# A change to a kernel

A Trainium2 kernel in raw Bass. Each change is traced through the code before it is run; then its result is given, and at the end why.

## The inputs

The reference program's inputs, by name, type and shape:

~~~text
r_dense: float32 [2048, 13]
r_sparse: int32 [2048, 26]
L0_rec_tables: float32 [26, 1250, 32]
L0_rec_lin_sparse_w: float32 [26, 1250]
L0_rec_lin_dense_w: float32 [13]
L0_rec_conv1_w: float32 [128, 676]
L0_rec_conv1_b: float32 [128]
L0_rec_conv2_w: float32 [128, 1664]
L0_rec_conv2_b: float32 [128]
L0_rec_cin_w: float32 [128, 1]
L0_rec_cin_b: float32 [1]
L0_rec_W1: float32 [845, 1024]
L0_rec_b1: float32 [1024]
L0_rec_W2: float32 [1024, 512]
L0_rec_b2: float32 [512]
L0_rec_W3: float32 [512, 256]
L0_rec_b3: float32 [256]
L0_rec_deep_w: float32 [256, 1]
L0_rec_deep_b: float32 [1]
L0_rec_bias: float32 [1]
~~~

## The kernel

This version passes the check below.

~~~python
from contextlib import ExitStack
import numpy as np
import concourse.bass as bass
from concourse import mybir
F32 = mybir.dt.float32
BF16 = mybir.dt.bfloat16
I32 = mybir.dt.int32
ALU = mybir.AluOpType
ACT = mybir.ActivationFunctionType
AX_X = mybir.AxisListType.X
P = 128
B, M, V, D, ND = 2048, 26, 1250, 32, 13
ROW = D + 1
TILES = B // P
STEP_D = 8
STEPS = D // STEP_D
COLS = STEP_D * P
CHUNK = 512
H = 64
PARTS = 3
PM = PARTS * M
PAIRS = M // 2
K1 = 3
F1N, F2N, F3N = 1024, 512, 256
KD = 7
DEEP_ROWS = M * ROW + ND
LAST_E = M * ROW - (KD - 1) * P
LAST_K = LAST_E + ND
GROUPS = B // CHUNK
HP_SLOTS = 4
UNITS = [0, 1, 2, 3, 4, "A", 5, ("K", 0), 6, ("K", 1), 7, ("K", 2), 8, 9, 10, 11, 12]
UNITS_LAST = list(range(PAIRS))
N_UNITS = len(UNITS)
N_PRODUCTS = PAIRS + K1
POS_A = UNITS.index("A")
PROLOGUE_UNITS = 1 + K1
def pair_rows():
    rows = [(k, p) for k in range(K1) for p in range(P)]
    free = {h: [r for r in rows if r[1] % M == h] for h in range(M)}
    second = {}
    for h in range(M):
        for gap in range(M // 2 + 1):
            m = (h + gap) % M
            if gap == M // 2 and h > m:
                continue
            own, other = (h, m) if free[h] else (m, h)
            second[free[own].pop(0)] = other
    assert len(second) == M * (M + 1) // 2
    return second
def is_product(unit):
    return unit != "A"
def products_before(units, pos):
    return sum(is_product(u) for u in units[:pos])
def build(nc, table, sparse, dense_t, lin_dense, pair_a, pair_b, w2rows, conv1_b, conv2_b, cin_w,
          scalars, W1, b1, W2, b2, W3, b3, deep_w, sel_first, sel_second, sel_pair, ident_b, ident_f,
          out):
    with ExitStack() as ctx:
        def sb(name, shape, dt=F32):
            return ctx.enter_context(nc.sbuf_tensor(name, shape, dt))
        def pb(name, shape, dt=F32):
            return ctx.enter_context(nc.psum_tensor(name, shape, dt))
        def sem(name):
            return ctx.enter_context(nc.semaphore(name))
        raw_idx = sb("raw_idx", [P, TILES, M], I32)
        field_base = sb("field_base", [P, TILES, M], I32)
        wrapped = sb("wrapped", [P, TILES, M])
        idx_all = sb("idx_all", [P, TILES, M], I32)
        idx_stage = sb("idx_stage", [P, M], I32)
        idb = sb("idb", [P, P], BF16)
        idf = sb("idf", [P, P])
        selA = sb("selA", [PM, P], BF16)
        selK = sb("selK", [PM, K1, P], BF16)
        selJ = sb("selJ", [PM, PAIRS, P], BF16)
        w1a = sb("w1a", [P, K1, P])
        w1b = sb("w1b", [P, K1, P])
        w1s = sb("w1s", [P, K1, P])
        w2s = sb("w2s", [P, PAIRS, H])
        bias1 = sb("bias1", [P, 1])
        bias2 = sb("bias2", [P, 1])
        wd1 = sb("wd1", [P, KD, F1N])
        wd2 = sb("wd2", [P, F1N // P, F2N])
        wd3 = sb("wd3", [P, F2N // P, F3N])
        bd1 = sb("bd1", [P, F1N // P])
        bd2 = sb("bd2", [P, F2N // P])
        bd3 = sb("bd3", [P, F3N // P])
        wdo = sb("wdo", [P, F3N // P])
        cw1 = sb("cw1", [H + ND, 1])
        cw2 = sb("cw2", [P, 1])
        sc3 = sb("sc3", [P, 3])
        bias_out = sb("bias_out", [P, 1])
        emb = sb("emb", [P, M, ROW])
        rem = sb("rem", [P, M, D])
        parts = sb("parts", [P, D, PM], BF16)
        deep_t = sb("deep_t", [P, KD, B])
        x0t = [sb(f"x0t{i}", [PM, COLS], BF16) for i in range(2)]
        first_both = sb("first_both", [P, 2, COLS])
        first = [first_both[:, i, :] for i in range(2)]
        xk_both = sb("xk_both", [P, 2, COLS])
        xk = [xk_both[:, i, :] for i in range(2)]
        r1_both = sb("r1_both", [P, 2, COLS])
        r1 = [r1_both[0:H, i, :] for i in range(2)]
        r2 = [sb(f"r2_{i}", [P, CHUNK]) for i in range(2)]
        hp_all = sb("hp_all", [P, HP_SLOTS, COLS])
        hp = [hp_all[:, i, :] for i in range(HP_SLOTS)]
        sum1 = sb("sum1", [H + ND, B])
        sum2 = sb("sum2", [P, B])
        tmp1 = sb("tmp1", [H, P])
        tmp2 = sb("tmp2", [P, P])
        lin_sum = sb("lin_sum", [P, TILES])
        h1 = hp_all[:, :, :].rearrange("p s (a n) -> p (s a) n", n=CHUNK)
        h2 = xk_both[:, :, :].rearrange("p s (a n) -> p (s a) n", n=CHUNK)
        h3 = [both[:, :, :].rearrange("p s n -> p (s n)") for both in (first_both, r1_both)]
        orow = r2[0][:, :]
        bc = [pb(f"bc{i}", [P, COLS]) for i in range(2)]
        xn = pb("xn", [P, COLS])
        y2 = pb("y2", [P, CHUNK])
        tr = pb("tr", [P, CHUNK])
        tr_b = tr[:, :].bitcast(BF16)
        idx_loaded = sem("idx_loaded")
        sel_loaded = sem("sel_loaded")
        w1_loaded = sem("w1_loaded")
        w2_loaded = sem("w2_loaded")
        deep_loaded = sem("deep_loaded")
        end_loaded = sem("end_loaded")
        iota_done = sem("iota_done")
        idx_step = sem("idx_step")
        w1_summed = sem("w1_summed")
        bias_summed = sem("bias_summed")
        idx_staged = sem("idx_staged")
        pool_held = sem("pool_held")
        gathered = sem("gathered")
        split = sem("split")
        lin_done = sem("lin_done")
        x0t_turned = sem("x0t_turned")
        x0t_copied = sem("x0t_copied")
        deep_turned = sem("deep_turned")
        deep_copied = sem("deep_copied")
        spread = sem("spread")
        first_copied = sem("first_copied")
        multiplied = sem("multiplied")
        contracted = sem("contracted")
        xn_read = sem("xn_read")
        y2_read = sem("y2_read")
        r1_reduced = sem("r1_reduced")
        r1_added = sem("r1_added")
        r2_reduced = sem("r2_reduced")
        r2_added = sem("r2_added")
        acc_ready = sem("acc_ready")
        act_done = sem("act_done")
        out_ready = sem("out_ready")
        row_ready = sem("row_ready")
        stored = sem("stored")
        def spread_by(s, pos):
            return s * N_UNITS + (PROLOGUE_UNITS + pos + 1)
        def product_by(s, pos, units=UNITS):
            return s * N_PRODUCTS + (K1 + products_before(units, pos + 1))
        def products_through(s):
            return s * N_PRODUCTS + K1
        SPLITS = 4
        GATHERED = 16 * M
        def over_tiles(eng, tile):
            tile(0, True, False)
            with eng.Fori(1, TILES - 1) as t:
                tile(t, False, False)
            tile(TILES - 1, False, True)
        block = ctx.enter_context(nc.Block())
        @block.sync
        def _(sp):
            sp.dma_start(raw_idx[:, :, :], sparse.rearrange("(t p) m -> p t m", p=P)).then_inc(idx_loaded, 16)
            for dst, src in ((idb[:, :], ident_b), (selA[:, :], sel_first),
                             (selK[:, :, :], sel_second), (selJ[:, :, :], sel_pair)):
                sp.dma_start(dst, src).then_inc(sel_loaded, 16)
            for dst, src in ((w1a[:, :, :], pair_a), (w1b[:, :, :], pair_b),
                             (bias1[:, :], conv1_b.rearrange("(p o) -> p o", o=1))):
                sp.dma_start(dst, src).then_inc(w1_loaded, 16)
            sp.dma_start(w2s[:, :, :], w2rows).then_inc(w2_loaded, 16)
            for c in range(2):
                sp.dma_start(bias2[H * c:H * c + H, :], conv2_b[H:2 * H].rearrange("(p o) -> p o", o=1)).then_inc(w2_loaded, 16)
            for dst, src in ((idf[:, :], ident_f),
                             (deep_t[LAST_E:LAST_K, KD - 1, :], dense_t),
                             (wd1[:, 0:KD - 1, :], W1[0:(KD - 1) * P, :].rearrange("(k p) n -> p k n", p=P)),
                             (wd1[0:LAST_K, KD - 1, :], W1[(KD - 1) * P:DEEP_ROWS, :]),
                             (wd2[:, :, :], W2.rearrange("(k p) n -> p k n", p=P)),
                             (wd3[:, :, :], W3.rearrange("(k p) n -> p k n", p=P)),
                             (bd1[:, :], b1),
                             (bd2[:, :], b2),
                             (bd3[:, :], b3)):
                sp.dma_start(dst, src).then_inc(deep_loaded, 16)
            for dst, src in ((wdo[:, :], deep_w),
                             (cw1[0:H, :], cin_w[0:H, :]), (cw2[0:H, :], cin_w[H:2 * H, :]),
                             (cw2[H:P, :], cin_w[H:2 * H, :]),
                             (cw1[H:H + ND, :], lin_dense.rearrange("(p o) -> p o", o=1)),
                             (sum1[H:H + ND, :], dense_t), (sc3[:, :], scalars)):
                sp.dma_start(dst, src).then_inc(end_loaded, 16)
            sp.wait_ge(row_ready, GROUPS)
            sp.dma_start(out.rearrange("(g n) -> g n", n=CHUNK),
                         orow[0:32 * (GROUPS - 1) + 1:32, :]).then_inc(stored, 16)
            sp.wait_ge(stored, 16)
        SEL_LOADED, W1_LOADED, W2_LOADED, DEEP_LOADED, END_LOADED = 64, 48, 48, 144, 112
        @block.gpsimd
        def _(pool):
            nc.gpsimd.iota(field_base[:, :, :], [[0, TILES], [V, M]], base=0, channel_multiplier=0).then_inc(iota_done, 1)
            def hold():
                pool.sem_inc(pool_held, 1)
            def gather(t):
                hold()
                nc.gpsimd.tensor_copy(idx_stage[:, :], idx_all[:, bass.ds(t, 1), :].rearrange("p a m -> p (a m)")).then_inc(idx_staged, 1)
                pool.wait_ge(idx_staged, t + 1)
                hold()
                for m in range(M):
                    nc.gpsimd.indirect_dma_start(
                        out=emb[:, m, :], out_offset=None, in_=table,
                        in_offset=bass.IndirectOffsetOnAxis(ap=idx_stage[:, m:m + 1], axis=0)).then_inc(gathered, 16)
            def split_parts(t):
                def part(i):
                    return parts[:, :, i * M:(i + 1) * M].rearrange("p d m -> p m d")
                pool.wait_ge(gathered, t * GATHERED + GATHERED)
                hold()
                nc.gpsimd.tensor_copy(part(0), emb[:, :, 0:D]).then_inc(split, 1)
                pool.wait_ge(split, t * SPLITS + 1)
                nc.gpsimd.tensor_tensor(rem[:, :, :], emb[:, :, 0:D], part(0), ALU.subtract).then_inc(split, 1)
                pool.wait_ge(split, t * SPLITS + 2)
                hold()
                nc.gpsimd.tensor_copy(part(1), rem[:, :, :]).then_inc(split, 1)
                pool.wait_ge(split, t * SPLITS + 3)
                nc.gpsimd.tensor_tensor(part(2), rem[:, :, :], part(1), ALU.subtract).then_inc(split, 1)
            pool.wait_ge(idx_step, 4)
            gather(0)
            split_parts(0)
            def next_tile(t):
                pool.wait_ge(split, t * SPLITS + SPLITS)
                pool.wait_ge(deep_turned, t * 2 + 2)
                pool.wait_ge(lin_done, t + 1)
                gather(t + 1)
                pool.wait_ge(x0t_turned, t * STEPS + STEPS)
                split_parts(t + 1)
            with pool.Fori(0, TILES - 1) as t:
                next_tile(t)
        @block.vector
        def _(dve):
            dve.wait_ge(idx_loaded, 16)
            nc.vector.tensor_scalar(wrapped[:, :, :], raw_idx[:, :, :], 0.0, float(V), ALU.is_lt, ALU.mult).then_inc(idx_step, 1)
            dve.wait_ge(idx_step, 1)
            nc.vector.tensor_tensor(wrapped[:, :, :], wrapped[:, :, :], raw_idx[:, :, :], ALU.add).then_inc(idx_step, 1)
            dve.wait_ge(idx_step, 2)
            nc.vector.tensor_scalar(wrapped[:, :, :], wrapped[:, :, :], 0.0, float(V - 1), ALU.max, ALU.min).then_inc(idx_step, 1)
            dve.wait_ge(idx_step, 3)
            dve.wait_ge(iota_done, 1)
            nc.vector.tensor_tensor(idx_all[:, :, :], wrapped[:, :, :], field_base[:, :, :], ALU.add).then_inc(idx_step, 1)
            dve.wait_ge(w1_loaded, W1_LOADED)
            nc.vector.tensor_tensor(w1s[:, :, :], w1a[:, :, :], w1b[:, :, :], ALU.add).then_inc(w1_summed, 1)
            dve.wait_ge(end_loaded, END_LOADED)
            nc.vector.tensor_reduce(bias_out[:, :], sc3[:, :], AX_X, ALU.add).then_inc(bias_summed, 1)
            def product(number, slot, ready, other):
                n, local = number
                dve.wait_ge(spread, ready)
                if local >= HP_SLOTS or not isinstance(n, int):
                    dve.wait_ge(contracted, n - HP_SLOTS + 1)
                nc.vector.tensor_tensor(hp[local % HP_SLOTS][:, :], bc[slot][:, :], other, ALU.mult).then_inc(multiplied, 1)
            dve.wait_ge(first_copied, 1)
            for k in range(K1):
                product((k, k), (1 + k) % 2, 2 + k, first[0][:, :])
            def reduce_r1(t, sl):
                s = t * STEPS + sl
                dve.wait_ge(xn_read, s + 1)
                if sl > 0:
                    if sl > 1 or not isinstance(t, int) or t > 0:
                        dve.wait_ge(r1_added, t * (STEPS - 1) + (sl - 1))
                    dst = tmp1[:, :]
                else:
                    dst = sum1[0:H, bass.ds(t * P, P)]
                nc.vector.tensor_reduce(dst, r1[sl % 2][:, :].rearrange("p (q b) -> p b q", b=P), AX_X, ALU.add).then_inc(r1_reduced, 1)
            def add_r1(t, sl):
                dve.wait_ge(r1_reduced, t * STEPS + (sl + 1))
                acc = sum1[0:H, bass.ds(t * P, P)]
                nc.vector.tensor_tensor(acc, acc, tmp1[:, :], ALU.add).then_inc(r1_added, 1)
            def reduce_r2(t, sl):
                s = t * STEPS + sl
                dve.wait_ge(y2_read, s + 1)
                if sl > 0:
                    if sl > 1 or not isinstance(t, int) or t > 0:
                        dve.wait_ge(r2_added, t * (STEPS - 1) + (sl - 1))
                    dst = tmp2[:, :]
                else:
                    dst = sum2[:, bass.ds(t * P, P)]
                nc.vector.tensor_reduce(dst, r2[sl % 2][:, :].rearrange("p (q b) -> p b q", b=P), AX_X, ALU.add).then_inc(r2_reduced, 1)
            def add_r2(t, sl):
                dve.wait_ge(r2_reduced, t * STEPS + (sl + 1))
                acc = sum2[:, bass.ds(t * P, P)]
                nc.vector.tensor_tensor(acc, acc, tmp2[:, :], ALU.add).then_inc(r2_added, 1)
            def tile(t, is_first, is_last):
                for sl in range(STEPS):
                    s = t * STEPS + sl
                    units = UNITS_LAST if is_last and sl == STEPS - 1 else UNITS
                    before = (t, sl - 1) if sl else (t - 1, STEPS - 1)
                    has_before = not (is_first and sl == 0)
                    dve.wait_ge(xn_read, s + 1)
                    for pos, unit in enumerate(units):
                        if unit == "A":
                            continue
                        if unit == ("K", 0):
                            dve.wait_ge(first_copied, s + 2)
                        other = xk[sl % 2] if isinstance(unit, int) else first[(sl + 1) % 2]
                        local = K1 + products_before(units, pos)
                        product((s * N_PRODUCTS + local, local + (0 if is_first and sl == 0 else HP_SLOTS)),
                                (sl + pos) % 2, spread_by(s, pos), other[:, :])
                        if pos == 1:
                            reduce_r1(t, sl)
                        if pos == 3 and sl:
                            add_r1(t, sl)
                        if pos == 6 and has_before:
                            reduce_r2(*before)
                        if pos == 8 and has_before and before[1]:
                            add_r2(*before)
                        if pos == 9 and sl == 0:
                            dve.wait_ge(gathered, t * GATHERED + GATHERED)
                            nc.vector.tensor_reduce(lin_sum[:, bass.ds(t, 1)], emb[:, :, D], AX_X, ALU.add).then_inc(lin_done, 1)
            over_tiles(dve, tile)
            reduce_r2(TILES - 1, STEPS - 1)
            add_r2(TILES - 1, STEPS - 1)
        N_ACC = (F1N + F2N + F3N) // P
        LAST_PRODUCT = product_by(TILES * STEPS - 1, PAIRS - 1, UNITS_LAST)
        @block.tensor
        def _(pe):
            def turn_x0(t, sl):
                for q in range(STEP_D):
                    last = nc.tensor.transpose(tr_b[0:PM, q * P:(q + 1) * P], parts[:, sl * STEP_D + q, :], idb[:, :])
                last.then_inc(x0t_turned, 1)
            def turn_deep(ks):
                numbers = emb[:, :, :].rearrange("p m e -> p (m e)")
                for i, k in enumerate(ks):
                    n = min(P, M * ROW - k * P)
                    last = nc.tensor.transpose(tr[0:n, i * P:(i + 1) * P], numbers[:, k * P:k * P + n], idf[:, :])
                last.then_inc(deep_turned, 1)
            def broadcast(unit, slot, sl):
                x = x0t[sl % 2] if isinstance(unit, int) else x0t[(sl + 1) % 2]
                sel = selJ[:, unit, :] if isinstance(unit, int) else selA[:, :] if unit == "A" else selK[:, unit[1], :]
                for c in range(2):
                    last = nc.tensor.matmul(bc[slot][:, c * CHUNK:(c + 1) * CHUNK], sel, x[:, c * CHUNK:(c + 1) * CHUNK],
                                            start=True, stop=True)
                last.then_inc(spread, 1)
            def contract(unit, slot):
                for c in range(2):
                    src = hp[slot][:, c * CHUNK:(c + 1) * CHUNK]
                    if isinstance(unit, int):
                        last = nc.tensor.matmul(y2[H * c:H * c + H, :], w2s[:, unit, :], src,
                                                start=(unit == 0), stop=(unit == PAIRS - 1))
                    else:
                        last = nc.tensor.matmul(xn[:, c * CHUNK:(c + 1) * CHUNK], w1s[:, unit[1], :], src,
                                                start=(unit[1] == 0), stop=(unit[1] == K1 - 1))
                last.then_inc(contracted, 1)
            pe.wait_ge(sel_loaded, SEL_LOADED)
            pe.wait_ge(split, SPLITS)
            turn_x0(0, 0)
            pe.wait_ge(x0t_copied, 1)
            broadcast("A", 0, -1)
            broadcast(("K", 0), 1, -1)
            pe.wait_ge(first_copied, 1)
            broadcast(("K", 1), 0, -1)
            pe.wait_ge(w1_summed, 1)
            for k in range(K1):
                pe.wait_ge(multiplied, k + 1)
                if k == 0:
                    broadcast(("K", 2), 1, -1)
                contract(("K", k), k % HP_SLOTS)
            pe.wait_ge(w2_loaded, W2_LOADED)
            pe.wait_ge(deep_loaded, DEEP_LOADED)
            def tile(t, is_first, is_last):
                def contract_unit(units, s, pos):
                    unit = units[pos]
                    if not is_product(unit):
                        return
                    pe.wait_ge(multiplied, product_by(s, pos, units))
                    if unit == 0 and not (isinstance(s, int) and s == 0):
                        pe.wait_ge(y2_read, s)
                    if unit == ("K", 0):
                        pe.wait_ge(xn_read, s + 1)
                    contract(unit, (K1 + products_before(units, pos)) % HP_SLOTS)
                for sl in range(STEPS):
                    s = t * STEPS + sl
                    final = is_last and sl == STEPS - 1
                    units = UNITS_LAST if final else UNITS
                    for pos, unit in enumerate(units):
                        if pos >= 2 and units[pos - 2] == "A":
                            pe.wait_ge(first_copied, s + 2)
                        elif pos >= 2:
                            pe.wait_ge(multiplied, product_by(s, pos - 2, units))
                        else:
                            pe.wait_ge(multiplied, products_through(s) + (pos - 1))
                        if pos == 0:
                            pe.wait_ge(x0t_copied, s + 1)
                        if unit == "A":
                            pe.wait_ge(x0t_copied, s + 2)
                        broadcast(unit, (sl + pos) % 2, sl)
                        if pos == 2 and not final:
                            if sl == STEPS - 1:
                                pe.wait_ge(split, t * SPLITS + 2 * SPLITS)
                                turn_x0(t + 1, 0)
                            else:
                                if sl == 1:
                                    pe.wait_ge(deep_copied, t * 2 + 2)
                                turn_x0(t, sl + 1)
                        if sl == 0 and pos == 6:
                            pe.wait_ge(gathered, t * GATHERED + GATHERED)
                            pe.wait_ge(x0t_copied, s + 2)
                            turn_deep(range(4))
                        if sl == 0 and pos == 10:
                            pe.wait_ge(deep_copied, t * 2 + 1)
                            turn_deep(range(4, KD))
                        if pos >= 2:
                            contract_unit(units, s, pos - 2)
                        elif not (is_first and sl == 0):
                            contract_unit(UNITS, s - 1, N_UNITS - 2 + pos)
                if is_last:
                    for pos in range(PAIRS - 2, PAIRS):
                        contract_unit(UNITS_LAST, TILES * STEPS - 1, pos)
            over_tiles(pe, tile)
            def deep_group(g, is_first):
                cols = bass.ds(g * CHUNK, CHUNK)
                base = g * N_ACC
                def layer(at, tiles, weights, rows, rhs, inputs):
                    for m in range(tiles):
                        a = at + m
                        if not (is_first and a < 2):
                            pe.wait_ge(act_done, base + (a - 1))
                        for k in range(rows):
                            if m == 0 and inputs is not None:
                                pe.wait_ge(act_done, base + (inputs + k + 1))
                            kp = LAST_K if inputs is None and k == rows - 1 else P
                            last = nc.tensor.matmul(bc[a % 2][:, 0:CHUNK], weights[0:kp, k, m * P:(m + 1) * P],
                                                    rhs(k, kp), start=(k == 0), stop=(k == rows - 1))
                        last.then_inc(acc_ready, 1)
                layer(0, F1N // P, wd1, KD, lambda k, kp: deep_t[0:kp, k, cols], None)
                layer(F1N // P, F2N // P, wd2, F1N // P, lambda k, kp: h1[:, k, :], 0)
                layer((F1N + F2N) // P, F3N // P, wd3, F2N // P, lambda k, kp: h2[:, k, :], F1N // P)
            pe.wait_ge(multiplied, LAST_PRODUCT)
            pe.wait_ge(deep_copied, 2 * TILES)
            deep_group(0, True)
            with pe.Fori(1, GROUPS) as g:
                deep_group(g, False)
            pe.wait_ge(end_loaded, END_LOADED)
            pe.wait_ge(xn_read, TILES * STEPS)
            pe.wait_ge(r1_reduced, TILES * STEPS)
            pe.wait_ge(r1_added, TILES * (STEPS - 1))
            pe.wait_ge(r2_added, TILES * (STEPS - 1))
            pe.wait_ge(lin_done, TILES)
            terms = [(cw1[:, :], sum1[:, :]), (cw2[:, :], sum2[:, :])]
            terms += [(wdo[:, k:k + 1], h3[k]) for k in range(F3N // P)]
            for n, (w, x) in enumerate(terms):
                if n == 2:
                    pe.wait_ge(act_done, GROUPS * N_ACC)
                for g in range(GROUPS):
                    nc.tensor.matmul(xn[32 * g:32 * g + 1, 0:CHUNK], w, x[:, g * CHUNK:(g + 1) * CHUNK],
                                     start=(n == 0), stop=False, skip_group_check=True)
            for c in range(CHUNK // P):
                for g in range(GROUPS):
                    t = g * (CHUNK // P) + c
                    last = nc.tensor.matmul(xn[32 * g:32 * g + 1, c * P:(c + 1) * P], lin_sum[:, t:t + 1], idf[:, :],
                                            start=False, stop=True, skip_group_check=True)
            last.then_inc(out_ready, 1)
        @block.scalar
        def _(act):
            act.wait_ge(w1_loaded, W1_LOADED)
            def copy_x0(s, sl):
                act.wait_ge(x0t_turned, s + 1)
                nc.scalar.activation(x0t[sl % 2][:, :], tr_b[0:PM, :], ACT.Copy).then_inc(x0t_copied, 1)
            def read_xn(slot):
                nc.scalar.activation(xk[slot][0:H, :], xn[0:H, :], ACT.Sigmoid, bias=bias1[0:H, :])
                nc.scalar.activation(xk[slot][H:P, :], xn[0:H, :], ACT.Sigmoid, bias=bias1[0:H, :])
                nc.scalar.activation(r1[slot][:, :], xn[H:P, :], ACT.Sigmoid, bias=bias1[H:P, :]).then_inc(xn_read, 1)
            def read_y2(s, slot, count, is_early):
                act.wait_ge(contracted, count)
                if not is_early:
                    act.wait_ge(r2_reduced, s - 1)
                nc.scalar.activation(r2[slot][:, :], y2[:, :], ACT.Sigmoid, bias=bias2[:, :]).then_inc(y2_read, 1)
            copy_x0(0, 0)
            act.wait_ge(spread, 1)
            nc.scalar.activation(first[0][:, :], bc[0][:, :], ACT.Copy).then_inc(first_copied, 1)
            act.wait_ge(contracted, K1)
            read_xn(0)
            act.wait_ge(w2_loaded, W2_LOADED)
            def tile(t, is_first, is_last):
                for sl in range(STEPS):
                    s = t * STEPS + sl
                    start = is_first and sl == 0
                    if not start:
                        read_y2(s - 1, (sl + 1) % 2, products_through(s), is_first and sl <= 2)
                    if is_last and sl == STEPS - 1:
                        continue
                    act.wait_ge(spread, s * N_UNITS + PROLOGUE_UNITS)
                    copy_x0(s + 1, sl + 1)
                    act.wait_ge(spread, spread_by(s, POS_A))
                    if not start:
                        act.wait_ge(multiplied, products_through(s - 1) if not (is_first and sl == 1) else K1)
                    slot = (sl + POS_A) % 2
                    nc.scalar.activation(first[(sl + 1) % 2][:, :], bc[slot][:, :], ACT.Copy).then_inc(first_copied, 1)
                    if sl == 0:
                        for half in range(2):
                            act.wait_ge(deep_turned, t * 2 + (half + 1))
                            cols = bass.ds(t * P, P)
                            if half == 0:
                                nc.scalar.activation(deep_t[:, 0:4, cols], tr[:, :].rearrange("p (k b) -> p k b", b=P),
                                                     ACT.Copy).then_inc(deep_copied, 1)
                            else:
                                nc.scalar.activation(deep_t[:, 4:6, cols], tr[:, 0:2 * P].rearrange("p (k b) -> p k b", b=P), ACT.Copy)
                                nc.scalar.activation(deep_t[0:LAST_E, 6, cols], tr[0:LAST_E, 2 * P:3 * P],
                                                     ACT.Copy).then_inc(deep_copied, 1)
                    act.wait_ge(contracted, product_by(s, UNITS.index(("K", K1 - 1))))
                    if not start:
                        act.wait_ge(multiplied, products_through(s))
                        act.wait_ge(r1_reduced, s)
                    read_xn((sl + 1) % 2)
            over_tiles(act, tile)
            read_y2(TILES * STEPS - 1, (TILES * STEPS - 1) % 2, LAST_PRODUCT, False)
            def deep_group(g):
                base = g * N_ACC
                a = 0
                for tiles, bias, dst in ((F1N // P, bd1, h1), (F2N // P, bd2, h2), (F3N // P, bd3, None)):
                    for m in range(tiles):
                        act.wait_ge(acc_ready, base + (a + 1))
                        to = dst[:, m, :] if dst is not None else h3[m][:, bass.ds(g * CHUNK, CHUNK)]
                        nc.scalar.activation(to, bc[a % 2][:, 0:CHUNK], ACT.Tanh, bias=bias[:, m:m + 1]).then_inc(act_done, 1)
                        a += 1
            act.wait_ge(deep_loaded, DEEP_LOADED)
            act.wait_ge(r1_reduced, TILES * STEPS)
            with act.Fori(0, GROUPS) as g:
                deep_group(g)
            act.wait_ge(bias_summed, 1)
            act.wait_ge(out_ready, 1)
            for g in range(GROUPS):
                r = slice(32 * g, 32 * g + 1)
                nc.scalar.activation(orow[r, :], xn[r, 0:CHUNK], ACT.Identity, bias=bias_out[r, :]).then_inc(row_ready, 1)
def kernel(r_dense, r_sparse, L0_rec_tables, L0_rec_lin_sparse_w, L0_rec_lin_dense_w, L0_rec_conv1_w,
           L0_rec_conv1_b, L0_rec_conv2_w, L0_rec_conv2_b, L0_rec_cin_w, L0_rec_cin_b, L0_rec_W1, L0_rec_b1,
           L0_rec_W2, L0_rec_b2, L0_rec_W3, L0_rec_b3, L0_rec_deep_w, L0_rec_deep_b, L0_rec_bias):
    import concourse.bacc as _bacc
    from concourse import mybir as _mybir
    from concourse.bass_utils import run_bass_kernel_spmd as _run
    f = np.asarray
    table = np.concatenate([f(L0_rec_tables).reshape(M * V, D), f(L0_rec_lin_sparse_w).reshape(M * V, 1)], axis=1)
    w1t = np.concatenate([f(L0_rec_conv1_w).T, np.zeros((1, P), np.float32)])
    row_a = np.full((P, K1), M * M)
    row_b = np.full((P, K1), M * M)
    second = pair_rows()
    for (k, p), m in second.items():
        h = p % M
        row_a[p, k] = h * M + m
        if m != h:
            row_b[p, k] = m * M + h
    w2 = f(L0_rec_conv2_w)[H:].reshape(H, H, PAIRS, 2).transpose(3, 1, 2, 0).reshape(P, PAIRS, H)
    deep1 = np.zeros((DEEP_ROWS, F1N), np.float32)
    deep1[:M * ROW].reshape(M, ROW, F1N)[:, :D] = f(L0_rec_W1)[:M * D].reshape(M, D, F1N)
    deep1[M * ROW:] = f(L0_rec_W1)[M * D:]
    bf = _mybir.dt.np(_mybir.dt.bfloat16)
    sel_first = np.zeros((PARTS, M, P), bf)
    sel_second = np.zeros((PARTS, M, K1, P), bf)
    sel_pair = np.zeros((PARTS, M, PAIRS, P), bf)
    for p in range(P):
        sel_first[:, p % M, p] = 1
        for j in range(PAIRS):
            sel_pair[:, 2 * j + p // H, j, p] = 1
    for (k, p), m in second.items():
        sel_second[:, m, k, p] = 1
    ins = {
        "table": table, "sparse": f(r_sparse), "dense_t": f(r_dense).T, "lin_dense": f(L0_rec_lin_dense_w),
        "pair_a": w1t[row_a], "pair_b": w1t[row_b], "w2rows": w2, "conv1_b": f(L0_rec_conv1_b),
        "conv2_b": f(L0_rec_conv2_b), "cin_w": f(L0_rec_cin_w),
        "scalars": np.tile(np.concatenate([f(L0_rec_cin_b), f(L0_rec_deep_b), f(L0_rec_bias)]), (P, 1)),
        "W1": deep1, "b1": f(L0_rec_b1).reshape(-1, P).T, "W2": f(L0_rec_W2), "b2": f(L0_rec_b2).reshape(-1, P).T, "W3": f(L0_rec_W3),
        "b3": f(L0_rec_b3).reshape(-1, P).T, "deep_w": f(L0_rec_deep_w).reshape(-1, P).T,
        "sel_first": sel_first.reshape(PM, P), "sel_second": sel_second.reshape(PM, K1, P),
        "sel_pair": sel_pair.reshape(PM, PAIRS, P),
        "ident_b": np.eye(P, dtype=bf), "ident_f": np.eye(P, dtype=np.float32),
    }
    nc = _bacc.Bacc("TRN2", target_bir_lowering=False, num_devices=1)
    arrays, args = {}, []
    for name, a in ins.items():
        a = np.ascontiguousarray(a)
        arrays[name] = a
        args.append(nc.dram_tensor(name, a.shape, _mybir.dt.from_np(a.dtype), kind="ExternalInput").ap())
    args.append(nc.dram_tensor("result", (B,), _mybir.dt.float32, kind="ExternalOutput").ap())
    build(nc, *args)
    r = _run(nc, [arrays], core_ids=[0])
    return r.results[0]["result"]
~~~

## The check

Each version is built for the chip and then run in the instruction-level simulator with its race detector on. The run must end, and the outputs must be finite and agree with the reference within bounds. A version can fail by a data race, a semaphore race, a deadlock, NaN or inf, wrong values, a read of memory that it has not written, or a refusal by the build. The simulator fills memory that was never written with NaN and refuses most reads of bytes that still belong to an earlier tile.

## Change 1, to the kernel above

~~~diff
--- before.py
+++ after.py
@@ -31,6 +31,10 @@
 UNITS = [0, 1, 2, 3, 4, "A", 5, ("K", 0), 6, ("K", 1), 7, ("K", 2), 8, 9, 10, 11, 12]
 UNITS_LAST = list(range(PAIRS))
 N_UNITS = len(UNITS)
+BY_DMA = [1, 3, 6, 7, 9, 11]
+N_SPREADS = N_UNITS - len(BY_DMA)
+XB_SLOTS = 3
+PER_SLOT = len(BY_DMA) // XB_SLOTS
 N_PRODUCTS = PAIRS + K1
 POS_A = UNITS.index("A")
 PROLOGUE_UNITS = 1 + K1
@@ -51,6 +55,10 @@
     return unit != "A"
 def products_before(units, pos):
     return sum(is_product(u) for u in units[:pos])
+def is_spread(unit):
+    return unit not in BY_DMA
+def spreads_before(units, pos):
+    return sum(is_spread(u) for u in units[:pos])
 def build(nc, table, sparse, dense_t, lin_dense, pair_a, pair_b, w2rows, conv1_b, conv2_b, cin_w,
           scalars, W1, b1, W2, b2, W3, b3, deep_w, sel_first, sel_second, sel_pair, ident_b, ident_f,
           out):
@@ -61,9 +69,6 @@
             return ctx.enter_context(nc.psum_tensor(name, shape, dt))
         def sem(name):
             return ctx.enter_context(nc.semaphore(name))
-        raw_idx = sb("raw_idx", [P, TILES, M], I32)
-        field_base = sb("field_base", [P, TILES, M], I32)
-        wrapped = sb("wrapped", [P, TILES, M])
         idx_all = sb("idx_all", [P, TILES, M], I32)
         idx_stage = sb("idx_stage", [P, M], I32)
         idb = sb("idb", [P, P], BF16)
@@ -71,8 +76,6 @@
         selA = sb("selA", [PM, P], BF16)
         selK = sb("selK", [PM, K1, P], BF16)
         selJ = sb("selJ", [PM, PAIRS, P], BF16)
-        w1a = sb("w1a", [P, K1, P])
-        w1b = sb("w1b", [P, K1, P])
         w1s = sb("w1s", [P, K1, P])
         w2s = sb("w2s", [P, PAIRS, H])
         bias1 = sb("bias1", [P, 1])
@@ -102,8 +105,18 @@
         r2 = [sb(f"r2_{i}", [P, CHUNK]) for i in range(2)]
         hp_all = sb("hp_all", [P, HP_SLOTS, COLS])
         hp = [hp_all[:, i, :] for i in range(HP_SLOTS)]
+        xb = [sb(f"xb{i}", [P, COLS]) for i in range(XB_SLOTS)]
+        rows = nc.dram_tensor("x0_rows", (2, M, COLS), F32, kind="Internal").ap()
         sum1 = sb("sum1", [H + ND, B])
         sum2 = sb("sum2", [P, B])
+        IDX_N = TILES * M
+        def at_start(n, first_col, shape):
+            return sum2[:, first_col:first_col + n].rearrange(shape[0], **shape[1])
+        raw_idx = at_start(IDX_N, 0, ("p (t m) -> p t m", {"m": M})).bitcast(I32)
+        field_base = at_start(IDX_N, IDX_N, ("p (t m) -> p t m", {"m": M})).bitcast(I32)
+        wrapped = at_start(IDX_N, 2 * IDX_N, ("p (t m) -> p t m", {"m": M}))
+        w1a = at_start(K1 * P, 3 * IDX_N, ("p (k o) -> p k o", {"k": K1}))
+        w1b = at_start(K1 * P, 3 * IDX_N + K1 * P, ("p (k o) -> p k o", {"k": K1}))
         tmp1 = sb("tmp1", [H, P])
         tmp2 = sb("tmp2", [P, P])
         lin_sum = sb("lin_sum", [P, TILES])
@@ -128,6 +141,7 @@
         bias_summed = sem("bias_summed")
         idx_staged = sem("idx_staged")
         pool_held = sem("pool_held")
+        sp_held = sem("sp_held")
         gathered = sem("gathered")
         split = sem("split")
         lin_done = sem("lin_done")
@@ -137,6 +151,8 @@
         deep_copied = sem("deep_copied")
         spread = sem("spread")
         first_copied = sem("first_copied")
+        rows_written = sem("rows_written")
+        filled = [sem(f"filled{i}") for i in range(XB_SLOTS)]
         multiplied = sem("multiplied")
         contracted = sem("contracted")
         xn_read = sem("xn_read")
@@ -150,8 +166,10 @@
         out_ready = sem("out_ready")
         row_ready = sem("row_ready")
         stored = sem("stored")
-        def spread_by(s, pos):
-            return s * N_UNITS + (PROLOGUE_UNITS + pos + 1)
+        def spread_by(s, pos, units=UNITS):
+            return s * N_SPREADS + (PROLOGUE_UNITS + spreads_before(units, pos + 1))
+        def bc_slot(sl, units, pos):
+            return (sl * N_SPREADS + spreads_before(units, pos)) % 2
         def product_by(s, pos, units=UNITS):
             return s * N_PRODUCTS + (K1 + products_before(units, pos + 1))
         def products_through(s):
@@ -192,6 +210,52 @@
                              (cw1[H:H + ND, :], lin_dense.rearrange("(p o) -> p o", o=1)),
                              (sum1[H:H + ND, :], dense_t), (sc3[:, :], scalars)):
                 sp.dma_start(dst, src).then_inc(end_loaded, 16)
+            def hold():
+                sp.sem_inc(sp_held, 1)
+            def write_rows(s, sl):
+                sp.wait_ge(first_copied, s + 1)
+                hold()
+                sp.dma_start(rows[sl % 2, :, :], first[sl % 2][0:M, :]).then_inc(rows_written, 16)
+            def fill(s, sl, n, is_first):
+                u, slot = BY_DMA[n], n % XB_SLOTS
+                if n == 0:
+                    sp.wait_ge(rows_written, s * 16 + 16)
+                    hold()
+                before = BY_DMA[n - XB_SLOTS]
+                if n >= XB_SLOTS:
+                    sp.wait_ge(multiplied, product_by(s, UNITS.index(before)))
+                    hold()
+                elif not is_first:
+                    sp.wait_ge(multiplied, product_by(s - 1, UNITS.index(before)))
+                    hold()
+                sp.dma_start(xb[slot][:, :], rows[sl % 2, 2 * u:2 * u + 2, :].unsqueeze(1).to_broadcast([2, H, COLS])
+                             ).then_inc(filled[slot], 16)
+            write_rows(0, 0)
+            for n in range(XB_SLOTS):
+                fill(0, 0, n, True)
+            def tile(t, is_first, is_last):
+                for sl in range(STEPS):
+                    s = t * STEPS + sl
+                    final = is_last and sl == STEPS - 1
+                    for n in range(XB_SLOTS, len(BY_DMA)):
+                        u = BY_DMA[n - XB_SLOTS]
+                        if final:
+                            sp.wait_ge(multiplied, product_by(s, UNITS_LAST.index(u), UNITS_LAST))
+                            hold()
+                            sp.dma_start(xb[n % XB_SLOTS][:, :],
+                                         rows[sl % 2, 2 * BY_DMA[n]:2 * BY_DMA[n] + 2, :].unsqueeze(1).to_broadcast([2, H, COLS])
+                                         ).then_inc(filled[n % XB_SLOTS], 16)
+                        else:
+                            fill(s, sl, n, False)
+                    if final:
+                        continue
+                    for slot in range(XB_SLOTS):
+                        sp.wait_ge(filled[slot], s * (16 * PER_SLOT) + 16 * PER_SLOT)
+                        hold()
+                    write_rows(s + 1, sl + 1)
+                    for n in range(XB_SLOTS):
+                        fill(s + 1, sl + 1, n, False)
+            over_tiles(sp, tile)
             sp.wait_ge(row_ready, GROUPS)
             sp.dma_start(out.rearrange("(g n) -> g n", n=CHUNK),
                          orow[0:32 * (GROUPS - 1) + 1:32, :]).then_inc(stored, 16)
@@ -251,15 +315,15 @@
             nc.vector.tensor_tensor(w1s[:, :, :], w1a[:, :, :], w1b[:, :, :], ALU.add).then_inc(w1_summed, 1)
             dve.wait_ge(end_loaded, END_LOADED)
             nc.vector.tensor_reduce(bias_out[:, :], sc3[:, :], AX_X, ALU.add).then_inc(bias_summed, 1)
-            def product(number, slot, ready, other):
+            def product(number, spread_rows, other):
                 n, local = number
-                dve.wait_ge(spread, ready)
                 if local >= HP_SLOTS or not isinstance(n, int):
                     dve.wait_ge(contracted, n - HP_SLOTS + 1)
-                nc.vector.tensor_tensor(hp[local % HP_SLOTS][:, :], bc[slot][:, :], other, ALU.mult).then_inc(multiplied, 1)
+                nc.vector.tensor_tensor(hp[local % HP_SLOTS][:, :], spread_rows, other, ALU.mult).then_inc(multiplied, 1)
             dve.wait_ge(first_copied, 1)
             for k in range(K1):
-                product((k, k), (1 + k) % 2, 2 + k, first[0][:, :])
+                dve.wait_ge(spread, 2 + k)
+                product((k, k), bc[(1 + k) % 2][:, :], first[0][:, :])
             def reduce_r1(t, sl):
                 s = t * STEPS + sl
                 dve.wait_ge(xn_read, s + 1)
@@ -302,8 +366,15 @@
                             dve.wait_ge(first_copied, s + 2)
                         other = xk[sl % 2] if isinstance(unit, int) else first[(sl + 1) % 2]
                         local = K1 + products_before(units, pos)
+                        if is_spread(unit):
+                            dve.wait_ge(spread, spread_by(s, pos, units))
+                            spread_rows = bc[bc_slot(sl, units, pos)]
+                        else:
+                            n = BY_DMA.index(unit)
+                            spread_rows = xb[n % XB_SLOTS]
+                            dve.wait_ge(filled[n % XB_SLOTS], s * (16 * PER_SLOT) + 16 * (n // XB_SLOTS + 1))
                         product((s * N_PRODUCTS + local, local + (0 if is_first and sl == 0 else HP_SLOTS)),
-                                (sl + pos) % 2, spread_by(s, pos), other[:, :])
+                                spread_rows[:, :], other[:, :])
                         if pos == 1:
                             reduce_r1(t, sl)
                         if pos == 3 and sl:
@@ -381,17 +452,24 @@
                     final = is_last and sl == STEPS - 1
                     units = UNITS_LAST if final else UNITS
                     for pos, unit in enumerate(units):
-                        if pos >= 2 and units[pos - 2] == "A":
-                            pe.wait_ge(first_copied, s + 2)
-                        elif pos >= 2:
-                            pe.wait_ge(multiplied, product_by(s, pos - 2, units))
-                        else:
-                            pe.wait_ge(multiplied, products_through(s) + (pos - 1))
                         if pos == 0:
                             pe.wait_ge(x0t_copied, s + 1)
                         if unit == "A":
                             pe.wait_ge(x0t_copied, s + 2)
-                        broadcast(unit, (sl + pos) % 2, sl)
+                        if is_spread(unit):
+                            earlier = [q for q in range(pos) if is_spread(units[q])]
+                            if len(earlier) >= 2:
+                                q = earlier[-2]
+                                if units[q] == "A":
+                                    pe.wait_ge(first_copied, s + 2)
+                                else:
+                                    pe.wait_ge(multiplied, product_by(s, q, units))
+                            elif is_first and sl == 0:
+                                pe.wait_ge(multiplied, K1 - 1 + len(earlier))
+                            else:
+                                q = [q for q in range(N_UNITS) if is_spread(UNITS[q])][len(earlier) - 2]
+                                pe.wait_ge(multiplied, product_by(s - 1, q))
+                            broadcast(unit, bc_slot(sl, units, pos), sl)
                         if pos == 2 and not final:
                             if sl == STEPS - 1:
                                 pe.wait_ge(split, t * SPLITS + 2 * SPLITS)
@@ -487,12 +565,13 @@
                         read_y2(s - 1, (sl + 1) % 2, products_through(s), is_first and sl <= 2)
                     if is_last and sl == STEPS - 1:
                         continue
-                    act.wait_ge(spread, s * N_UNITS + PROLOGUE_UNITS)
+                    act.wait_ge(spread, s * N_SPREADS + PROLOGUE_UNITS)
                     copy_x0(s + 1, sl + 1)
                     act.wait_ge(spread, spread_by(s, POS_A))
                     if not start:
                         act.wait_ge(multiplied, products_through(s - 1) if not (is_first and sl == 1) else K1)
-                    slot = (sl + POS_A) % 2
+                        act.wait_ge(rows_written, s * 16)
+                    slot = bc_slot(sl, UNITS, POS_A)
                     nc.scalar.activation(first[(sl + 1) % 2][:, :], bc[slot][:, :], ACT.Copy).then_inc(first_copied, 1)
                     if sl == 0:
                         for half in range(2):
~~~

### Trace

1. Hunks in order.
   - Constants: `BY_DMA = [1, 3, 6, 7, 9, 11]`, `N_SPREADS` = 17 − 6 = 11, `XB_SLOTS` = 3, `PER_SLOT` = 2; helpers `is_spread` and `spreads_before`.
   - SBUF: `raw_idx`, `field_base`, `wrapped`, `w1a`, `w1b` become views of `sum2`. Three `xb` buffers and the DRAM tensor `rows` (2, 26, 1024) are new.
   - Semaphores: `sp_held`, `rows_written`, `filled[0..2]`. `spread_by` counts 11 per step, and `bc_slot` replaces `(sl + pos) % 2`.
   - Sync: `write_rows`, `fill` and a tile loop.
   - Vector: `product` takes its rows from `bc` or `xb`.
   - Tensor: six units lose their broadcast, and the slot-reuse waits are rewritten.
   - Scalar: new spread count, `bc_slot`, and a wait on `rows_written`.

2. Space, in bytes per partition. Indices, identities, selectors, w1s, w2s and the two biases: 11760. Deep weights and small vectors bring 61000. emb 3432, rem 3328, parts 4992: 72752. deep_t 57344: 130096. x0t 4096, first 8192, xk 8192, r1 8192, r2 4096: 162864. hp 16384, xb 12288: 191536. sum1 and sum2 16384: 207920. tmp1, tmp2, lin_sum 1088: 209008. About 208 KiB is about 212800, so about 3800 remain; rounding about fifteen tiny tensors to 32 bytes costs under 500. PSUM is unchanged at 8 banks.

3. Views of `sum2`: IDX_N = 416. Columns are raw_idx 0–415, field_base 416–831, wrapped 832–1247, w1a 1248–1631, w1b 1632–2015. The end, 2016, is below 2048, and the views do not overlap. Each is written by its load, the iota or Vector before it is read, under the same waits as before.

4. Can `reduce_r2` overwrite a view still in use? The first such write, columns 0–127, comes in step 1. Loads and iota were awaited by `idx_loaded`, `iota_done` and `w1_loaded`. The last index read increments `idx_step` to 4; Pool waits for it, then come `split`, the PE broadcast, and `dve.wait_ge(spread, 2 + k)`. The read of w1a and w1b increments `w1_summed`; PE waits for that before its first `contract`, and Vector later waits on `contracted`. Both reads are ordered by semaphores before the reuse.

5. `bc` slots. The spread positions in UNITS are 0, 2, 4, 5, 6, 7, 9, 11, 12, 14, 16: eleven. The prologue uses slots 0, 1, 0, 1, so step 0 starts at slot 0. Step 1 starts at slot 11 % 2 = 1. A tile holds 88 spreads, an even count, so using `sl` alone is right. A takes (11·sl + 3) % 2 on both PE and Scalar.

6. Slot-reuse waits on PE. In step 0, `K1 - 1 + len(earlier)` gives 2 and then 3: ("K", 1) freed slot 0 and ("K", 2) freed slot 1. In step s, position 0 waits for position 14 of s − 1, and position 2 for position 16. Position 6 waits for position 4; position 7 has q = 5, which is A, and waits `first_copied` s + 2. The final step uses positions 0, 2, 4, 5, 8, 10, 12 with UNITS_LAST counts, and its first two look back into UNITS. Every reuse is covered.

7. Does removing broadcasts expose `x0t` or `tr`? Scalar's `copy_x0(s + 1)` waits `spread` ≥ 11s + 4, exactly the end of step s − 1, the last integer-unit reader of that buffer. `turn_x0` follows `x0t_copied` s + 1 at position 0, and `deep_copied` is awaited at sl = 1. `turn_deep` keeps its own waits. Contractions still wait for their own product, `xn_read` or `y2_read`.

8. Row values. `sel_first` puts field p % 26 on partition p, so partitions 0–25 of `first` are the fields. `first[sl % 2]` holds step s, complete at `first_copied` = s + 1, which `write_rows` awaits. A fill repeats rows 2u and 2u + 1 64 times each, matching `sel_pair[:, 2 * j + p // H, j, p]`. Columns keep q·128 + b.

9. `xb` reuse. Fill n = 3 waits for product 1, n = 4 for product 3, n = 5 for product 6. For n = 0, 1, 2 of the next step, the negative index gives units 7, 9, 11 in step s, the last users of slots 0, 1, 2. Values for unit 1: step 0 waits filled[0] ≥ 16, unit 7 waits 32, step 1 unit 1 waits 48, step 127 units 1 and 7 wait 4080 and 4096. Could two fills share one semaphore in flight? Each later fill follows a product that awaited the earlier fill's full count, so no.

10. `rows` and `first` reuse. `write_rows(s + 1)` follows all three `filled` at 32s + 32, so step s − 1's readers of the same half are finished as well. The DMA page of the Trainium skill says one queue does not order dependent transfers; here fill n = 0 waits `rows_written` at 16s + 16, and later fills are behind it on SP. Scalar overwrites `first[(sl + 1) % 2]` after `rows_written` ≥ 16s, which is the completion of `write_rows(s - 1)`. At s = 1 that is 16, for first[0].

11. Is there a cycle? SP in step s needs products 1, 3, 6, then `first_copied` s + 2, then products 7, 9, 11. Product 7 needs fill 3, issued after product 1; product 11 needs fill 5, issued after product 6. Scalar copies A before it waits for `deep_turned`, and PE's transposes at positions 6 and 10 need only earlier copies and, at position 6, the tile's own gathers (`gathered`). HP slots still lag by four products. Every chain runs forward. In the final step SP issues fills 3–5 and skips the rest; Vector consumes all six.

12. End phase. `h3[0]` aliases `first_both`. The last `write_rows` completed before the last fills, those before LAST_PRODUCT, and that before PE's deep matmuls and Scalar's tanh writes. `orow` is untouched.

13. Operands. Vector reads two SBUF tensors, both starting at partition 0, which is legal. The fills are plain fp32 copies on HWDGE, with a broadcast on the DRAM source only; repeating a source is allowed. The destination is [128, 1024] while the source is [2, 64, 1024]: equal element counts but different ranks. No printed line shows whether the builder compares shapes, and the Trainium skill does not say. The leading 2 limits the engines used, which costs time only.

14. Weighing: no race, cycle or wrong index was found. The riskiest new access is the DMA refill of `xb`, closed by `sp.wait_ge(multiplied, product_by(s - 1, UNITS.index(before)))` and its in-step counterpart. The remaining doubt is acceptance of the differing ranks by the build. The forecast is a pass.

Verdict before the run: it passes the check (chance of passing: 80 in 100).

### Result

The version passed the check.

## Why change 1 passed

A near version deadlocked:

~~~text
DeadlockException: Deadlock detected!
simulate(): machine quiescent with 13 timeline(s) still parked — deadlock:
  The program has branches, so an instruction said to be still to come may never run.
  Core 0: DVE is stuck at I-1747 (EventSemaphore, just before kernel.py:322): spread (Sem120) is 704 and must be >= 706. Everything found on this core that adds to it has run; PE I-3070 (Matmult, kernel.py:410) is the last in program order.
  Core 0: ACT is stuck at I-3737 (EventSemaphore, just before kernel.py:553): contracted (Sem127) is 1023 and must be >= 1024. PE I-3079 (Matmult, kernel.py:417) would add 1, but comes 1 instruction after I-3078, where PE is stuck.
[cut]
~~~

From that version to this one:

~~~diff
--- before.py
+++ after.py
@@ -167,6 +167,6 @@
         row_ready = sem("row_ready")
         stored = sem("stored")
-        def spread_by(s, pos):
-            return s * N_SPREADS + (PROLOGUE_UNITS + spreads_before(UNITS, pos + 1))
+        def spread_by(s, pos, units=UNITS):
+            return s * N_SPREADS + (PROLOGUE_UNITS + spreads_before(units, pos + 1))
         def bc_slot(sl, units, pos):
             return (sl * N_SPREADS + spreads_before(units, pos)) % 2
@@ -368,5 +368,5 @@
                         local = K1 + products_before(units, pos)
                         if is_spread(unit):
-                            dve.wait_ge(spread, spread_by(s, pos))
+                            dve.wait_ge(spread, spread_by(s, pos, units))
                             spread_rows = bc[bc_slot(sl, units, pos)]
                         else:
~~~

The fragile place is the last step, where Vector runs `UNITS_LAST` while `spread_by` counts by default over `UNITS`. With TILES = 16 and STEPS = 4 the last step is s = 63. Its bc-fed positions are 0, 2, 4, 5, 8, 10 and 12, seven in all, so PE brings `spread` to 63·11 + 4 + 7 = 704.

Vector waits `spread_by(s, pos, units)`: 702, 703 and 704 at positions 8, 10 and 12. Each is exactly PE's count after that unit's broadcast.

The near version counted `spreads_before(UNITS, pos + 1)`. Over `UNITS`, positions 0 to 12 hold nine spreads, so position 12 waits for 693 + 4 + 9 = 706. Its waits at positions 8 and 10 were 703 and 704, late but reachable. The message shows this: `spread` is 704, must be 706, and everything that adds to it has run. Product 12 is never made, so PE's last contraction is held and `contracted` stays at 1023, where Scalar's LAST_PRODUCT wait needs 63·16 + 3 + 13 = 1024.

The deciding rule comes from the code and the message: a wait must count the increments of the list that the producer runs.

On a chip. No chip run of this version is shown, and a pass in the simulator leaves that open.

The trace in hindsight. The forecast was right. Steps 6 and 11 came nearest, but neither computed Vector's last `spread` waits, so "Every chain runs forward" rested on an uncounted place.
Step 5 is false: "A tile holds 88 spreads"; STEPS = 4 gives 44, still even, so the slot conclusion stands.
Step 9 is false: "step 127 units 1 and 7 wait 4080 and 4096"; the last step is 63 and the waits are 2032 and 2048.
The space sum and the other slot and reuse counts recount correctly. Step 13 left open whether the build accepts a [128, 1024] destination with a [2, 64, 1024] source; the pass settles that it does.

To carry over. When a change makes a semaphore count only some units and the last step runs a shorter unit list, compute the consumer's final wait over that list and compare it with the producer's total.
